# A change to a kernel

A Trainium2 kernel in raw Bass. Each change is traced through the code before it is run; then its result is given, and at the end why.

## The inputs

The reference program's inputs, by name, type and shape:

~~~text
x: float32 [8, 256, 512]
ctx_2048: float32 [8, 256, 512]
mask_BxS2_ff1: float32 [8, 256]
L0_xattn_Wq: float32 [512, 512]
L0_xattn_bq: float32 [512]
L0_xattn_Wk: float32 [512, 512]
L0_xattn_bk: float32 [512]
L0_xattn_Wv: float32 [512, 512]
L0_xattn_bv: float32 [512]
L0_xattn_Wqf: float32 [64, 32]
L0_xattn_Wkf: float32 [64, 32]
L0_xattn_Wo: float32 [512, 512]
L0_xattn_bo: float32 [512]
L0_ffn_w_gate: float32 [2048, 512]
L0_ffn_w_up: float32 [2048, 512]
L0_ffn_w_down: float32 [512, 2048]
L0_ffn_subln_weight: float32 [2048]
~~~

## The kernel

This version passes the check below. Parts that the changes do not touch are left out, as marked.

~~~python
from contextlib import ExitStack
import concourse.bass as bass
from concourse import mybir
F32 = mybir.dt.float32
F16 = mybir.dt.float16
BF16 = mybir.dt.bfloat16
I16 = mybir.dt.int16
I8 = mybir.dt.int8
ALU = mybir.AluOpType
ACT = mybir.ActivationFunctionType
AX_X = mybir.AxisListType.X
RADD = bass.bass_isa.ReduceOp.add
P = 128
B, S, H = 8, 256, 512
NH, HD, FD, FF = 16, 32, 64, 2048
T = B * S
NT = T // P
GT = 4
G = NT // GT
GN = GT * P
BPG = GN // S
TPB = S // P
KC = H // P
PAIRS = NH // 2
FK = FF // P
NC = 3 * KC
ROUND = 1.5 * 2.0 ** 23
CW = FF // 2
NCH = NC * FF // CW
CPM = NCH // 3
KVW = 2 * HD + 2
XT = 3
STATS2_AT = range(1, 7)
LARGEST2_AT, SCALE2_AT, QUANTISE2_AT, CUBES2_AT = 7, 8, (9, 10), 10
QUAD = P // HD
W_SCALE = 16.0
F_SCALE = 4.0
KV_DOWN = 2.0 ** -8
DEN_SCALE = W_SCALE * F_SCALE * 4.0
LN_EPS, SUB_EPS, CLIP_EPS, DEN_EPS = 1e-5, 1e-6, 1e-5, 1e-8
def units(text):
    return [(u[0], int(u[1:])) for u in text.split()]
TURNS = [
    units(
        "F0 F1 F2 F3 F4 F5 F6 F7 Q0 Q1 S0 S1 S2 S3 "
        "R0 R1 R2 R3 Q2 Q3 K0 V0 R4 R5 R6 R7 K1 K2 "
        "N0 N1 K3 N2 N3 N4 N5 V1 V2 W0 N6 N7 V3 "),
    units(
        "F0 F1 F2 F3 O0 F4 F5 O1 F6 F7 S0 S1 Q0 Q1 "
        "Q2 O2 R0 R1 R2 R3 K0 V0 Q3 S2 S3 K1 R4 R5 "
        "R6 R7 O3 K2 V1 N0 N1 N2 N3 N4 N5 V2 K3 V3 "
        "N6 N7 W0 "),
    units(
        "F0 F1 F2 F3 O0 O1 F4 F5 F6 F7 Q0 S0 S1 Q1 "
        "O2 S2 S3 Q2 R0 R1 R2 R3 V0 Q3 O3 R4 R5 R6 "
        "R7 K0 V1 N0 N1 K1 N2 N3 K2 N4 N5 N6 N7 K3 "
        "V2 V3 W0 "),
    units(
        "F0 F1 O0 F2 F3 F4 F5 F6 F7 Q0 S0 S1 Q1 S2 "
        "S3 Q2 Q3 R0 R1 R2 R3 R4 R5 R6 R7 O1 N0 N1 "
        "N2 N3 N4 N5 N6 N7 O2 O3 P0 P1 P2 P3 "),
]
ACT_AFTER = [
    {
        ("S", 1): (("wo",),),
        ("R", 1): (("weigh", 0),),
        ("R", 2): (("kvh",),),
        ("Q", 2): (("weigh", 1), ("weigh", 2)),
        ("K", 0): (("root1",),),
        ("R", 6): (("norm", 0),),
        ("R", 7): (("weigh", 3),),
        ("K", 1): (("norm", 1),),
        ("K", 2): (("weigh", 4),),
        ("N", 2): (("weigh", 5),),
        ("N", 3): (("norm", 2), ("weigh", 6)),
        ("V", 1): (("weigh", 7),),
        ("V", 2): (("norm", 3),),
    },
    {
        ("F", 0): (("weigh", 0),),
        ("O", 0): (("chunk", 0),),
        ("F", 5): (("chunk", 1),),
        ("O", 1): (("root1",), ("chunk", 2)),
        ("S", 0): (("chunk", 3), ("norm", 0)),
        ("Q", 1): (("weigh", 1),),
        ("O", 2): (("norm", 1),),
        ("R", 0): (("chunk", 4),),
        ("R", 1): (("norm", 2),),
        ("K", 0): (("weigh", 2),),
        ("S", 3): (("chunk", 5),),
        ("O", 3): (("weigh", 3), ("kvh",), ("weigh", 4)),
        ("N", 0): (("root2",),),
        ("N", 1): (("chunk", 6),),
        ("N", 2): (("chunk", 7),),
        ("V", 2): (("weigh", 5), ("weigh", 6)),
        ("V", 3): (("weigh", 7),),
        ("W", 0): (("norm", 3),),
    },
    {
        ("F", 3): (("chunk", 0),),
        ("O", 0): (("chunk", 1),),
        ("F", 4): (("chunk", 2), ("root1",)),
        ("S", 1): (("chunk", 3),),
        ("Q", 1): (("norm", 0),),
        ("O", 2): (("weigh", 0),),
        ("S", 2): (("chunk", 4),),
        ("R", 1): (("kvh",),),
        ("V", 0): (("weigh", 1), ("norm", 1)),
        ("Q", 3): (("chunk", 5),),
        ("R", 7): (("norm", 2),),
        ("K", 0): (("chunk", 6), ("chunk", 7)),
        ("V", 1): (("root2",), ("norm", 3)),
        ("N", 2): (("weigh", 2),),
        ("N", 4): (("weigh", 3),),
        ("N", 6): (("weigh", 4), ("weigh", 5)),
        ("N", 7): (("weigh", 6),),
        ("K", 3): (("weigh", 7),),
    },
    {
        ("S", 1): (("chunk", 0),),
        ("Q", 2): (("kvh",),),
        ("O", 1): (("chunk", 1),),
# ... lines 123 to 131 left out
DVE_AFTER = [
# ... lines 133 to 168 left out
STAGES = {
# ... lines 170 to 174 left out
    "R": "qfT: query features, transposed",
    "N": "numerators and denominators of the attention",
    "O": "output projection",
    "W": "total of a matrix's absolute raw weights, on all partitions",
}
PER = {s: sum(1 for u in TURNS[1] if u[0] == s) for s in STAGES}
def turn(o):
    found = []
    for s, i in TURNS[o]:
        stage, g = {"O": ("O", o - 1), "P": ("O", o), "K": ("K", o + 1), "V": ("V", o + 1)}.get(s, (s, o))
        found.append((stage, g, i))
    return found
def lay_out():
    bank, before, held = {}, {}, {}
# ... lines 189 to 191 left out
    for o in range(G):
        n = 0
        for u in turn(o):
            if u[0] in "NS" and u[2] % 2 == 0 and n % 8 == 7:
                n += 1
            bank[u], before[u] = n % 8, held[n % 8]
# ... lines 198 to 200 left out
BANK, BEFORE = lay_out()
class Chain:
    def __init__(self, eng, sem):
        self.eng, self.sem, self.base, self.turn, self.per, self.n = eng, sem, 0, None, 0, 0
    def start(self, turn=None, per=0, turns=1):
        self.turn, self.per, self.n, self.turns = turn, per, 0, turns
    def end(self):
        assert self.turn is None or self.n == self.per, (self.n, self.per)
        self.base += self.n * self.turns
    def __call__(self, instruction):
        self.n += 1
        instruction.then_inc(self.sem, 1)
        at = self.base + self.n
        if self.turn is not None:
            at = self.turn * self.per + at
        self.eng.wait_ge(self.sem, at)
def layer_kernel(nc, x, ctxT, maskT, wqT, wkT, wvT, woT, wqfT, wkfT, bqT, bkT, bv, bo, wffn, sublnw, out):
    with ExitStack() as top:
        def keep(name, shape, dt=F32):
            return top.enter_context(nc.sbuf_tensor(name, shape, dt))
        ps = top.enter_context(nc.psum_tensor("ps", [P, 8, 512], F32))
        xs = keep("xs", [P, NT, H])
        tern = keep("tern", [P, NC, FF], BF16)
        xq = keep("xq", [P, NT, H], I8)
        xmax = keep("xmax", [P, NT])
# ... lines 226 to 230 left out
        xqb_ok = top.enter_context(nc.semaphore("xqb_ok"))
        xqT_in = [top.enter_context(nc.semaphore(f"xqT_in_{k}")) for k in range(XT)]
        ln2 = SecondLN(keep, lambda name: top.enter_context(nc.semaphore(name)), xs, xq, xmax)
# ... lines 234 to 236 left out
def attention(nc, ps, xs, tern, area, ln2, wmean, x, ctxT, maskT, wqT, wkT, wvT, woT, wqfT, wkfT,
              bqT, bkT, bv, bo, wffn, xqb, xqT, xqb_ok, xqT_in):
    with ExitStack() as ctx:
        def sb(name, shape, dt=F32):
            return ctx.enter_context(nc.sbuf_tensor(name, shape, dt))
        def sem(name):
            return ctx.enter_context(nc.semaphore(name))
# ... lines 244 to 292 left out
        RAW = NC * FF // 2 // CW
# ... lines 294 to 337 left out
        def split_x(n):
            return o2[:, n % 2, :] if n in (2, 3) else xn2[:, n % 2, :]
        def normed(n):
            return o32[:, n - 1, :] if n in (1, 2) else xn[:, :]
        def landed(n):
            return 16 * (n // 2 + 1)
        def raw_place(m, j):
            if m == 0:
                return j, 1
            if m == 1:
                return (CPM + j // 2, 1) if j % 2 else (CPM // 2 + j // 2, 2)
            return CPM + j % 4, 2 if j >= CPM // 2 else 3
        SUM_ORDER = ((0, 1, 2, 3, 4, 5, 6, 7), (1, 3, 5, 7, 0, 2, 4, 6), (4, 5, 6, 7, 0, 1, 2, 3))
        def chunk_source(c):
            m, j = divmod(c, CPM)
            if m == 2 and j >= CPM // 2:
                return again[j - CPM // 2]
            return raw[:, raw_place(m, j)[0]]
        block = ctx.enter_context(nc.Block())
        @block.sync
        def _(sp):
# ... lines 359 to 378 left out
            def raw_chunk(m, j):
                slot = raw_place(m, j)[0]
                sp.dma_start(raw[:, slot], wffn[m * CPM + j]).then_inc(raw_in[slot], 16)
            def raw_up_odd(k):
                sp.wait_ge(w_low, 2)
                raw_chunk(1, 2 * k + 1)
            def raw_up_even(k):
                sp.wait_ge(rounded, CPM // 2 + k + 1)
                raw_chunk(1, 2 * k)
            def raw_down_late(k):
                sp.wait_ge(rounded, CPM + 2 * k + 2)
                raw_chunk(2, CPM // 2 + k)
            def raw_down_early(k):
                sp.wait_ge(weighed, 2 * CPM + k + 1)
                raw_chunk(2, k)
            def raw_down_again(k):
                if k < 2:
                    sp.wait_ge(filled["V"], G * GT)
                else:
                    sp.wait_ge(filled["Q"], G * KC)
                sp.dma_start(again[k], wffn[2 * CPM + CPM // 2 + k]).then_inc(again_in[k], 16)
            def load_x(o):
                if o < G:
                    sp.dma_start(xs[:, o * GT:(o + 1) * GT, :], x_dram[o]).then_inc(x_in[o], 16)
            def load_context(o):
                if o < G:
                    sp.wait_ge(ctx_split, o * KC)
                    sp.dma_start(ctxf, ctx_dram[o]).then_inc(ctx_in[o], 16)
            def turn_x(o, t):
                if o == G:
                    return
                n = o * GT + t
                if o > 0:
                    sp.wait_ge(filled["Q"], o * KC)
                sp.wait_ge(feat_ok, 1)
                sp.wait_ge(xn_split, n + 1)
                sp.dma_start_transpose(xT[:, :, t * P:t * P + P], split_x(n)).then_inc(xT_in[n % 2], 16)
            def turn_o(o, t):
                n = o * GT + t
                sp.wait_ge(wk_low, KC)
                if o > 0:
                    sp.wait_ge(filled["O"], (o - 1) * GT + t + 1)
                sp.wait_ge(o_split, n + 1)
                sp.dma_start_transpose(oT[:, :, t * P:t * P + P], o2[:, n % 2, :]).then_inc(oT_in[n % 2], 16)
# ... lines 423 to 481 left out
            for j in range(2):
                sp.wait_ge(xqb_ok, j + 1)
                sp.dma_start_transpose(xqT[:, j], xqb[:, j, :]).then_inc(xqT_in[j], 16)
        @block.gpsimd
        def _(pool):
            nc.gpsimd.memset(featf, 0.0).then_inc(feat_zero, 1)
            nc.gpsimd.memset(magic[:, 0:1], ROUND).then_inc(magic_ok, 1)
            nc.gpsimd.memset(magic[:, 1:2], -ROUND).then_inc(magic_ok, 1)
            nc.gpsimd.memset(zero[:, :], 0.0).then_inc(magic_ok, 1)
            nc.gpsimd.memset(ones[:, :], 1.0).then_inc(magic_ok, 1)
            nc.gpsimd.memset(kvf[:, :, :, :], 0.0).then_inc(kv_zero, 1)
            def mask_columns(o):
                if o == G:
                    return
                if o > 0:
                    pool.wait_ge(filled["S"], o * 2 * BPG)
                for m, v in ((maskh, vh), (maskl, vl)):
                    nc.gpsimd.tensor_copy(v[:, :, :, 2 * HD], m[:, o * GT:o * GT + GT].unsqueeze(2)
                                          .broadcast_to((P, GT, PAIRS))).then_inc(mask_cols, 1)
            def context_high(o):
                if o == G:
                    return
                pool.wait_ge(ctx_in[o], 16)
                pool.wait_ge(filled["K"], o * KC)
                pool.wait_ge(filled["V"], o * GT)
                pool.wait_ge(magic_ok, 3)
                nc.gpsimd.tensor_tensor(ctxh[:, 0, :], ctxf[:, 0, :], zero[:, :].broadcast_to((P, GN)), ALU.add)\
                    .then_inc(ctx_high, 1)
                for c in range(1, KC):
                    nc.gpsimd.tensor_scalar(ctxh[:, c, :], ctxf[:, c, :], 1.0, 0.0, ALU.mult, ALU.add)\
                        .then_inc(ctx_high, 1)
            def context_low(o):
                if o == G:
                    return
                for c in range(KC):
                    pool.wait_ge(ctx_high, o * KC + c + 1)
                    nc.gpsimd.tensor_tensor(ctxl[:, c, :], ctxf[:, c, :], ctxh[:, c, :], ALU.subtract)\
                        .then_inc(ctx_split, 1)
            def add_bias(o, t):
                pool.wait_ge(bo_in, 16)
                pool.wait_ge(xn_ok, o * GT + t + 1)
                xt = xs[:, o * GT + t, :]
                nc.gpsimd.tensor_tensor(xt, xt, bob[:, :], ALU.add).then_inc(xb_ok, 1)
            def x_tile(o, t):
                n = o * GT + t
                pool.wait_ge(xn_ok, n + 1)
                if n > 3:
                    pool.wait_ge(xT_in[n % 2], landed(n - 2))
                pool.wait_ge(magic_ok, 3)
                x, both = normed(n), split_x(n)
                nc.gpsimd.tensor_tensor(both[:, 0:H], x, zero[:, :].broadcast_to((P, H)), ALU.add).then_inc(xn_high, 1)
                pool.wait_ge(xn_high, n + 1)
                nc.gpsimd.tensor_tensor(both[:, H:2 * H], x, both[:, 0:H], ALU.subtract).then_inc(xn_split, 1)
            def o_tile(o, t):
                n = o * GT + t
                pool.wait_ge(drained["N"], 2 * n + 2)
                if n > 1:
                    pool.wait_ge(oT_in[n % 2], landed(n - 2))
                else:
                    pool.wait_ge(xT_in[n % 2], landed(GT - 2 + n))
                nc.gpsimd.tensor_tensor(o2[:, n % 2, 0:H], o32[:, n % 2, :], zero[:, :].broadcast_to((P, H)), ALU.add)\
                    .then_inc(o_high, 1)
                pool.wait_ge(o_high, n + 1)
                nc.gpsimd.tensor_tensor(o2[:, n % 2, H:2 * H], o32[:, n % 2, :], o2[:, n % 2, 0:H], ALU.subtract)\
                    .then_inc(o_split, 1)
            def kv_low(o):
                pool.wait_ge(kv_high, o + 1)
                nc.gpsimd.tensor_tensor(kvl[:, :], kvf[:, :], kvh[:, :], ALU.subtract).then_inc(kv_split, 1)
            for t in range(GT):
                x_tile(0, t)
            pool.wait_ge(bias_ok, 4)
            mask_columns(0)
            context_high(1)
# ... lines 555 to 609 left out
            add_bias(3, 3)
            pool.wait_ge(quantised, 2)
            for j in range(2):
                nc.gpsimd.tensor_copy(xqb[:, j, :], ln2.xq[:, j, :]).then_inc(xqb_ok, 1)
        @block.scalar
        def _(act):
# ... lines 616 to 620 left out
            def weight(n):
                act.wait_ge(w_in[n], 16)
                nc.scalar.activation(wh[n][:, :, :], wf[n], ACT.Copy, scale=W_SCALE).then_inc(w_high, 1)
            def hi(stage, count, out, in_, func, **kw):
                act.wait_ge(filled[stage], count)
                nc.scalar.activation(out, in_, func, **kw).then_inc(high[stage], 1)
            def hi_k(o, m):
                hi("K", o * KC + m + 1, qkTh[:, m, :], ps[:, BANK["K", o, m], :], ACT.Identity, bias=bqk[:, 0, m:m + 1])
            def hi_v(o, t):
                hi("V", o * GT + t + 1, vh[:, t, :, 0:2 * HD],
                   ps[:, BANK["V", o, t], :].rearrange("p (a e) -> p a e", a=PAIRS),
                   ACT.Copy, scale=masks[:, o * GT + t:o * GT + t + 1])
            def root(var, ready, to, done, count):
                act.wait_ge(ready, count)
                nc.scalar.activation(to[:, :], var[:, :], ACT.Sqrt).then_inc(done, 1)
            def normalise(o, t):
                n = o * GT + t
                act.wait_ge(rstd_ok, o + 1)
                if n > 2:
                    act.wait_ge(xn_split, n if n > GT - 1 else 1)
                nc.scalar.activation(normed(n), xs[:, n, :], ACT.Identity, bias=shift[:, t:t + 1],
                                     scale=rstd[:, t:t + 1]).then_inc(xn_ok, 1)
# ... lines 643 to 659 left out
            def weigh(m, n):
                slot, uses = raw_place(m, SUM_ORDER[m][n])
                if m == 0 and n == 0:
                    act.wait_ge(w_low, 1)
                act.wait_ge(raw_in[slot], 16 * uses)
                c = m * CPM + n
                if c > 0:
                    act.wait_ge(weighed, c)
                nc.scalar.activation(junk, raw[:, slot], ACT.Abs, accum_out=wsum[:, c:c + 1]).then_inc(weighed, 1)
# ... lines 669 to 681 left out
            def extra(o, what, at):
                if what == "kvh":
# ... lines 684 to 686 left out
                    nc.scalar.activation(kvh[:, :], kvf[:, :], ACT.Copy).then_inc(kv_high, 1)
                if what == "wo" and o == 0:
                    weight("o")
                if what == "weigh" and o < 3:
                    weigh(o, at)
                if what == "root1" and o + 1 < G:
                    root(lnv, ln_var, sd, ln_sd, o + 2)
                if what == "norm" and o + 1 < G:
                    normalise(o + 1, at)
                if what == "root2" and o > 0:
                    root(ln2.var, ln2.var_ok, ln2.sd, ln2.sd_ok, o)
                if what == "chunk" and o > 0:
                    chunk((o - 1) * CPM + at)
            for o in range(G):
                for at, (stage, g, i) in zip(TURNS[o], turn(o)):
                    if stage in "FQRKV":
# ... lines 703 to 713 left out
                        elif stage == "R":
                            act.wait_ge(filled["S"], g * 2 * BPG + (2 if i < QUAD else 4))
                            hi("R", g * PAIRS + i + 1, qf[0][:, i, :], acc, ACT.Relu)
                        elif stage == "K":
                            act.wait_ge(filled["R"], o * PAIRS + (i // 2 + 1) * QUAD)
                            hi_k(g, i)
                        elif stage == "V":
                            act.wait_ge(filled["S"], o * 2 * BPG + (2 if i < TPB else 4))
                            hi_v(g, i)
                    for what, *n in ACT_AFTER[o].get(at, ()):
                        extra(o, what, n[0] if n else None)
        @block.vector
        def _(dve):
# ... lines 727 to 733 left out
            def weight(n, count):
                dve.wait_ge(w_high, count)
                nc.vector.scalar_tensor_tensor(out=wl[n][:, :, :], in0=wf[n], scalar=W_SCALE,
                                               in1=wh[n][:, :, :], op0=ALU.mult, op1=ALU.subtract)\
                    .then_inc(w_low, 1)
            def low(stage, count, out, in0, in1, scalar, op0):
                dve.wait_ge(high[stage], count)
                nc.vector.scalar_tensor_tensor(out=out, in0=in0, scalar=scalar, in1=in1, op0=op0,
                                               op1=ALU.subtract).then_inc(drained[stage], 1)
            def low_k(o, m):
                low("K", o * KC + m + 1, qkTl[:, m, :], ps[:, BANK["K", o, m], :], qkTh[:, m, :], bqk[:, 0, m:m + 1],
                    ALU.add)
            def low_v(o, t):
                low("V", o * GT + t + 1, vl[:, t, :, 0:2 * HD],
                    ps[:, BANK["V", o, t], :].rearrange("p (a e) -> p a e", a=PAIRS),
                    vh[:, t, :, 0:2 * HD], masks[:, o * GT + t:o * GT + t + 1], ALU.mult)
            def first_stats(o):
                if o > 0:
                    dve.wait_ge(x_in[o], 16)
                for t in range(GT):
                    if o == 0:
                        dve.wait_ge(x0_in[t], 16)
                    nc.vector.bn_stats(st[:, t, :], xs[:, o * GT + t, :])
                mean_and_variance(nc, dve, link, st, mv, lnv, ln_var)
            def first_ln(o):
                dve.wait_ge(ln_sd, o + 1)
                newton(nc, link, sd, lnv, nt0, rstd)
                nc.vector.scalar_tensor_tensor(out=shift[:, :], in0=mv[:, :, 0], scalar=-1.0, in1=rstd[:, :],
                                               op0=ALU.mult, op1=ALU.mult).then_inc(rstd_ok, 1)
# ... lines 763 to 786 left out
            def sums(o, b):
# ... lines 788 to 792 left out
                kv = kvf[:, b]
                halves = [(slice(64 * s, 64 * s + 64), slice(HD * s, HD * s + HD)) for s in range(2)]
                for r, e in halves:
                    ins = nc.vector.tensor_tensor(kv[r, :, e], bvb[r], acc[r, :, 2 * HD:2 * HD + 1]
# ... lines 797 to 817 left out
            def added(o, i):
                n = o * GT + i
                dve.wait_ge(filled["O"], n + 1)
                dve.wait_ge(xb_ok, n + 1)
                nc.vector.scalar_tensor_tensor(out=xs[:, n, :], in0=ps[:, BANK["O", o, i], :], scalar=1.0 / W_SCALE,
                                               in1=xs[:, n, :], op0=ALU.mult, op1=ALU.add).then_inc(drained["O"], 1)
            def weight_scale(m):
                dve.wait_ge(filled["W"], m + 1)
                link(nc.vector.reduce_sum(wmean[:, m:m + 1], ps[:, BANK["W", m, 0], 0:CPM], AX_X))
                link(nc.vector.tensor_scalar(wmean[:, m:m + 1], wmean[:, m:m + 1], 1.0 / (H * FF), CLIP_EPS,
                                             ALU.mult, ALU.max))
                nc.vector.reciprocal(winv[:, m:m + 1], wmean[:, m:m + 1]).then_inc(winv_ok, 1)
            def extra(o, what, n):
                if what == "wo" and o == 0:
                    weight("o", 2)
                if o < G - 1:
# ... lines 834 to 846 left out
            for o in range(G):
                for at, (stage, g, i) in zip(TURNS[o], turn(o)):
                    acc = ps[:, BANK[stage, g, i], :]
                    if stage == "F":
                        t, h = divmod(i, 2)
                        parts = [k[:, t].rearrange("p (j h n) -> p j h n", j=2, h=2)[:, :, h] for k in kf]
                        low("F", g * 2 * GT + i + 1, parts[1], acc.rearrange("p (j n) -> p j n", j=2), parts[0],
                            0.0, ALU.max)
                    elif stage == "Q":
                        low("Q", g * KC + i + 1, qkTl[:, i, :], acc, qkTh[:, i, :], bqk[:, 1, i:i + 1], ALU.add)
                    elif stage == "S" and i % 2 == 1:
                        sums(g, i // 2)
                    elif stage == "R":
                        low("R", g * PAIRS + i + 1, qf[1][:, i, :], acc, qf[0][:, i, :], 0.0, ALU.max)
                    elif stage == "K":
                        low_k(g, i)
                    elif stage == "V":
                        low_v(g, i)
                    elif stage == "N" and i % 2 == 1:
                        divided(g, i // 2)
                    elif stage == "O":
# ... lines 868 to 870 left out
                    for what, *n in DVE_AFTER[o].get(at, ()):
                        extra(o, what, n[0] if n else None)
        @block.tensor
        def _(pe):
            def products(acc, pairs, first=True, last=True):
                for n, (a, b) in enumerate(pairs):
                    mm = nc.tensor.matmul(acc, a, b, start=first and n == 0, stop=last and n == len(pairs) - 1)
                return mm
            def split(a, b):
                return [(a[0], b[0]), (a[0], b[1]), (a[1], b[0])]
            def channels_first(n, src, c, m):
                return split([w[:, c, m * P:(m + 1) * P] for w in (wh[n], wl[n])], [s[:, c, :] for s in src])
            def tokens_first(n, src, c, t):
                return split([s[:, c, t * P:(t + 1) * P] for s in src], [w[:, c, :] for w in (wh[n], wl[n])])
            def bank_free(stage, o, i):
                before, group, index = BEFORE[stage, o, i]
                pe.wait_ge(winv_ok if before == "W" else drained[before], group * PER[before] + index + 1)
            def key_features(o, t):
                for h in range(2):
# ... lines 890 to 893 left out
                for c in range(KC):
                    for n, (k, f) in enumerate(terms):
                        for h in range(2):
                            rows = slice(64 * h, 64 * h + 64)
                            acc = ps[:, BANK["F", o, 2 * t + h], :].rearrange("p (j r k f) -> p j k r f", j=2, r=2, k=2)
                            mm = nc.tensor.matmul(acc[:, c // 2, c % 2], k[rows, c, t * P:(t + 1) * P],
                                                  f[rows, 0, P * h:P * h + P], start=(n == 0),
                                                  stop=(n == len(terms) - 1))
                            if n == len(terms) - 1 and c == KC - 1:
                                mm.then_inc(filled["F"], 1)
            def query_features(o, j):
# ... lines 905 to 908 left out
                for n, (f, q) in enumerate(terms):
                    for k in range(2):
                        for r in range(QUAD):
                            rows = slice(HD * r, HD * r + HD)
                            mm = nc.tensor.matmul(ps[FD * k:FD * k + FD, BANK["R", o, QUAD * j + r], :],
                                                  f[rows, 1, FD * r:FD * r + FD], q[rows, 2 * j + k, :],
                                                  start=(n == 0), stop=(n == len(terms) - 1))
                            if n == len(terms) - 1 and k == 1:
                                mm.then_inc(filled["R"], 1)
            def unit(stage, o, i):
# ... lines 919 to 931 left out
                elif stage == "Q":
                    pe.wait_ge(w_low, 1)
                    for k in range(2):
                        pe.wait_ge(xT_in[k], landed(o * GT + 2 + k))
                    mm = products(ps_bank, [x for c in range(KC) for x in channels_first("q", xTs, c, i)])
                elif stage == "V":
                    pe.wait_ge(ctx_split, (o + 1) * KC)
                    mm = products(ps_bank, [x for c in range(KC) for x in tokens_first("v", (ctxh, ctxl), c, i)])
                elif stage == "O":
                    pe.wait_ge(w_low, 2)
                    pe.wait_ge(oT_in[i % 2], landed(o * GT + i))
                    mm = products(ps_bank, [x for c in range(KC) for x in tokens_first("o", oTs, c, i)])
                elif stage == "W":
# ... lines 945 to 983 left out
def mean_and_variance(nc, dve, link, stats, means, var, ready):
    dve.drain()
    for t in range(GT):
        i = nc.vector.bn_aggr(means[:, t, :], stats[:, t, :])
    link(i)
    nc.vector.tensor_scalar(var[:, :], means[:, :, 1], LN_EPS, None, ALU.add).then_inc(ready, 1)
class SecondLN:
    def __init__(self, keep, sem, xs, xq, xmax):
        self.xs, self.xq, self.xmax = xs, xq, xmax
        self.stats = keep("ln2_stats", [P, GT, 6])
        self.means = keep("ln2_means", [P, GT, 2])
        self.var, self.sd = keep("ln2_var", [P, GT]), keep("ln2_sd", [P, GT])
        self.t, self.rstd = keep("ln2_t", [P, GT]), keep("ln2_rstd", [P, GT])
        self.ends = keep("ln2_ends", [P, 2, GT])
        self.qscale = keep("ln2_qscale", [P, GT])
        self.var_ok, self.sd_ok = sem("ln2_var_ok"), sem("ln2_sd_ok")
    def statistics(self, nc, dve, g, o, t):
        dve.drain()
        tile = self.xs[:, bass.ds(g * GT + (o * GT + t), 1), :]
        nc.vector.bn_stats(self.stats[:, t, :], tile)
        nc.vector.tensor_reduce(self.ends[:, 0, t:t + 1], tile, AX_X, ALU.max)
        nc.vector.tensor_reduce(self.ends[:, 1, t:t + 1], tile, AX_X, ALU.min)
    def statistic(self, nc, g, t, j):
        tile = self.xs[:, g * GT + t, :]
        if j == 0:
            nc.vector.bn_stats(self.stats[:, t, :], tile)
        else:
            nc.vector.tensor_reduce(self.ends[:, j - 1, t:t + 1], tile, AX_X, (ALU.max, ALU.min)[j - 1])
    def largest(self, nc, dve, link):
        ends, mean = self.ends, self.means[:, :, 0]
        mean_and_variance(nc, dve, link, self.stats, self.means, self.var, self.var_ok)
        nc.vector.tensor_tensor(ends[:, 0, :], ends[:, 0, :], mean, ALU.subtract)
        link(nc.vector.tensor_tensor(ends[:, 1, :], mean, ends[:, 1, :], ALU.subtract))
        link(nc.vector.tensor_tensor(ends[:, 0, :], ends[:, 0, :], ends[:, 1, :], ALU.max))
    def scale(self, nc, dve, link, g, o):
        ends, q = self.ends, self.qscale
        dve.wait_ge(self.sd_ok, g + (o + 1))
        newton(nc, link, self.sd, self.var, self.t, self.rstd)
        link(nc.vector.tensor_tensor(ends[:, 0, :], ends[:, 0, :], self.rstd[:, :], ALU.mult))
        nc.vector.tensor_scalar(self.xmax[:, bass.ds(g * GT + o * GT, GT)], ends[:, 0, :], CLIP_EPS, None, ALU.max)
        link(nc.vector.tensor_scalar(ends[:, 1, :], ends[:, 0, :], CLIP_EPS, None, ALU.max))
        link(nc.vector.reciprocal(q[:, :], ends[:, 1, :]))
        link(nc.vector.scalar_tensor_tensor(out=q[:, :], in0=q[:, :], scalar=127.0, in1=self.rstd[:, :],
                                            op0=ALU.mult, op1=ALU.mult))
    def quantise(self, nc, g, o, tiles):
        for t in tiles:
            at = bass.ds(g * GT + (o * GT + t), 1)
            i = nc.vector.tensor_scalar(self.xq[:, at, :], self.xs[:, at, :], self.means[:, t, 0:1],
                                        self.qscale[:, t:t + 1], ALU.subtract, ALU.mult)
        return i
def newton(nc, link, sd, var, t, rstd):
    link(nc.vector.reciprocal(rstd[:, :], sd[:, :]))
    link(nc.vector.tensor_tensor(t[:, :], rstd[:, :], rstd[:, :], ALU.mult))
    link(nc.vector.tensor_tensor(t[:, :], t[:, :], var[:, :], ALU.mult))
    link(nc.vector.tensor_scalar(t[:, :], t[:, :], -0.5, 1.5, ALU.mult, ALU.add))
    link(nc.vector.tensor_tensor(rstd[:, :], rstd[:, :], t[:, :], ALU.mult))
def ffn(nc, ps, xs, tern, xq, xqb, xqT, xqb_ok, xqT_in, xmax, ln2, wmean, sublnw, out):
    with ExitStack() as ctx:
        def sb(name, shape, dt=F32):
            return ctx.enter_context(nc.sbuf_tensor(name, shape, dt))
        def sem(name):
            return ctx.enter_context(nc.semaphore(name))
        NB = FF // 512
        PAIRED = 3
        R2 = 4
        HALF = FF // 2
        subln = sb("subln", [P, FF])
        relu = sb("relu", [P, 2, 512])
        relu2 = sb("relu2", [P, R2, 512])
        acts = sb("acts", [P, 2, FF])
        actg = sb("actg", [P, 2, FF])
        square = sb("square", [P, FF], BF16)
        aq = sb("aq", [P, 2, FF], BF16)
        aqT = sb("aqT", [P, 2, FK, P], BF16)
        res = sb("res", [P, 2, H])
        cube = sb("cube", [P, NT])
        cube2 = sb("cube2", [P, NT])
        down_scale = sb("down_scale", [P, 1])
        k3 = sb("k3", [P, 1])
        ssq, sd, top = sb("ssq", [P, NT]), sb("sdf", [P, NT]), sb("top", [P, NT])
        qs, dq = sb("qs", [P, NT]), sb("dq", [P, NT])
        amax = sb("amax", [P, NT, 2])
        mx, inv = sb("mx", [P, 1]), sb("inv", [P, 1])
        var, nt, rstd = sb("var", [P, 2]), sb("nt", [P, 2]), sb("rstdf", [P, 2])
        magic_up = sb("magic_up", [P, 1])
        eps = sb("eps", [P, 1])
        subln_in, magic_ok = sem("subln_in"), sem("magic_ok")
        G_filled, U_filled, relu_ok, relu2_ok = sem("G_filled"), sem("U_filled"), sem("relu_ok"), sem("relu2_ok")
        acts_ok, actg_ok, ssq_ok = sem("acts_ok"), sem("actg_ok"), sem("ssq_ok")
        cube_ok, sd_ok, qs_ok = sem("cube_ok"), sem("sd_ok"), sem("qs_ok")
        scaled_ok, aq_ok = sem("scaled_ok"), sem("aq_ok")
        D_filled, res_ok = sem("D_filled"), sem("res_ok")
        aqT_in = [sem(f"aqT_in_{k}") for k in range(2)]
        last_aqT_in = [sem(f"last_aqT_in_{h}") for h in range(2)]
        out_done = [sem(f"out_done_{k}") for k in range(2)]
        chain = sem("ffn_chain")
        gate_w = [tern[:, c, :] for c in range(KC)]
        up_w = [tern[:, KC + c, :] for c in range(KC)]
        down_w = tern[:, 2 * KC:3 * KC, :].rearrange("p c (k n) -> p (c k) n", n=H)
        out_dram = out.rearrange("(t p) h -> t p h", p=P)
        def gate_bank(u):
            return ps[:, 2 * (u % PAIRED), :]
        def up_bank(u):
            return ps[:, 2 * (u % PAIRED) + 1, :]
        def down_bank(s):
            return ps[:, 6 + s % 2, :]
        def landed(s, ring):
            return 16 * (s // ring + 1)
        block = ctx.enter_context(nc.Block())
        @block.sync
        def _(sp):
            sp.dma_start(subln[:, :], sublnw.rearrange("(a n) -> a n", a=1).broadcast_to((P, FF)))\
                .then_inc(subln_in, 16)
            for s in range(NT + 3):
                if s >= 3:
                    t = s - 3
                    sp.wait_ge(res_ok, t + 1)
                    sp.dma_start(out_dram[t], res[:, t % 2, :]).then_inc(out_done[t % 2], 16)
                j = s + 2
                if j < NT:
                    sp.wait_ge(xqb_ok, j + 1)
                    if j >= XT:
                        sp.wait_ge(U_filled, NB * (j - XT + 1))
                    sp.dma_start_transpose(xqT[:, j % XT], xqb[:, j % 2, :]).then_inc(xqT_in[j % XT], 16)
                if s == NT:
                    sp.wait_ge(D_filled, s - 2)
                    for h in range(2):
                        sp.wait_ge(aq_ok, s + h)
                        sp.dma_start_transpose(aqT[:, (s - 1) % 2, FK // 2 * h:FK // 2 * h + FK // 2],
                                               aq[:, (s - 1) % 2, HALF * h:HALF * h + HALF])\
                            .then_inc(last_aqT_in[h], 16)
                elif 1 <= s < NT:
                    sp.wait_ge(aq_ok, s)
                    if s >= 3:
                        sp.wait_ge(D_filled, s - 2)
                    sp.dma_start_transpose(aqT[:, (s - 1) % 2], aq[:, (s - 1) % 2, :])\
                        .then_inc(aqT_in[(s - 1) % 2], 16)
            for k in range(2):
                sp.wait_ge(out_done[k], 16 * NT // 2)
        @block.gpsimd
        def _(pool):
            nc.gpsimd.memset(magic_up[:, :], ROUND).then_inc(magic_ok, 1)
            nc.gpsimd.memset(eps[:, :], SUB_EPS).then_inc(magic_ok, 1)
            for s in range(NT):
                j = s + 2
                if j < NT:
                    pool.wait_ge(xqT_in[s % XT], landed(s, XT))
                    nc.gpsimd.tensor_copy(xqb[:, j % 2, :], xq[:, j, :]).then_inc(xqb_ok, 1)
                if s == 0:
                    pool.wait_ge(subln_in, 16)
                if s > 1:
                    pool.wait_ge(aq_ok, s - 1)
                for c in range(NB):
                    q = slice(512 * c, 512 * c + 512)
                    pool.wait_ge(acts_ok, NB * s + c + 1)
                    nc.gpsimd.tensor_tensor(actg[:, s % 2, q], acts[:, s % 2, q], subln[:, q], ALU.mult)\
                        .then_inc(actg_ok, 1)
        @block.scalar
        def _(act):
            def quarter(s, c):
                u = NB * s + c
                act.wait_ge(G_filled, u + 1)
                if u >= 2:
                    act.wait_ge(relu2_ok, u - 1)
                nc.scalar.activation(relu[:, u % 2, :], gate_bank(u), ACT.Relu).then_inc(relu_ok, 1)
                act.wait_ge(relu_ok, u + 1)
                if u >= R2:
                    act.wait_ge(acts_ok, u - R2 + 1)
                nc.scalar.activation(relu2[:, u % R2, :], relu[:, u % 2, :], ACT.Square).then_inc(relu2_ok, 1)
            def squares(s):
                act.wait_ge(acts_ok, NB * s + NB)
                if s > 0:
                    act.wait_ge(ssq_ok, s)
                nc.scalar.activation(square[:, :], acts[:, s % 2, :], ACT.Square, accum_out=ssq[:, s:s + 1])\
                    .then_inc(ssq_ok, 1)
            def root(s):
                act.wait_ge(magic_ok, 2)
                act.wait_ge(cube_ok, 1 if s < NT - GT else 2)
                act.wait_ge(ssq_ok, s + 1)
                nc.scalar.activation(sd[:, s:s + 1], ssq[:, s:s + 1], ACT.Sqrt, bias=eps[:, :],
                                     scale=cube2[:, s:s + 1]).then_inc(sd_ok, 1)
            def scaled(s):
                act.wait_ge(qs_ok, s + 1)
                width = FF if s < NT - 1 else HALF
                for at in range(0, FF, width):
                    part = actg[:, s % 2, at:at + width]
                    nc.scalar.activation(part, part, ACT.Identity, bias=magic_up[:, :], scale=qs[:, s:s + 1])\
                        .then_inc(scaled_ok, 1)
            for s in range(NT + 1):
                if s < NT:
                    quarter(s, 0)
                if s > 0:
                    squares(s - 1)
                    root(s - 1)
                if s < NT:
                    quarter(s, 1)
                    quarter(s, 2)
                if s > 0:
                    scaled(s - 1)
                if s < NT:
                    quarter(s, 3)
                if s == LARGEST2_AT:
                    act.wait_ge(ln2.var_ok, G)
                    nc.scalar.activation(ln2.sd[:, :], ln2.var[:, :], ACT.Sqrt).then_inc(ln2.sd_ok, 1)
        @block.vector
        def _(dve):
            link = Chain(dve, chain)
            link.start()
            def cubes(c):
                link(nc.vector.tensor_tensor(cube[:, c], xmax[:, c], xmax[:, c], ALU.mult))
                link(nc.vector.tensor_tensor(cube[:, c], cube[:, c], xmax[:, c], ALU.mult))
                link(nc.vector.tensor_scalar(cube[:, c], cube[:, c], k3[:, 0:1], None, ALU.mult))
                link(nc.vector.tensor_tensor(cube2[:, c], cube[:, c], cube[:, c], ALU.mult))
                i = nc.vector.tensor_scalar(cube2[:, c], cube2[:, c], 1.0 / FF, None, ALU.mult)
                i.then_inc(cube_ok, 1)
            link(nc.vector.tensor_tensor(k3[:, :], wmean[:, 0:1], wmean[:, 0:1], ALU.mult))
            link(nc.vector.tensor_scalar(k3[:, :], k3[:, :], wmean[:, 1:2], 127.0 ** -3, ALU.mult, ALU.mult))
            nc.vector.tensor_scalar(down_scale[:, :], wmean[:, 2:3], 1.0 / 127.0, None, ALU.mult)
            cubes(slice(0, NT - GT))
            def multiply(s, c):
                u = NB * s + c
                dve.wait_ge(relu2_ok, u + 1)
                dve.wait_ge(U_filled, u + 1)
                nc.vector.tensor_tensor(acts[:, s % 2, 512 * c:512 * c + 512], relu2[:, u % R2, :],
                                        up_bank(u), ALU.mult).then_inc(acts_ok, 1)
            def largest(s, h):
                dve.wait_ge(actg_ok, NB * s + 2 * h + 2)
                return nc.vector.tensor_reduce(amax[:, s, h:h + 1],
                                               actg[:, s % 2, HALF * h:HALF * h + HALF], AX_X,
                                               ALU.max, apply_absolute_value=True)
            def quantiser(s):
                col = slice(s, s + 1)
                link(largest(s, 1))
                link(nc.vector.scalar_tensor_tensor(out=mx[:, :], in0=amax[:, s, 0:1], scalar=amax[:, s, 1:2],
                                                    in1=cube[:, col], op0=ALU.max, op1=ALU.mult))
                dve.wait_ge(sd_ok, s + 1)
                link(nc.vector.scalar_tensor_tensor(out=top[:, col], in0=sd[:, col], scalar=CLIP_EPS,
                                                    in1=mx[:, :], op0=ALU.mult, op1=ALU.max))
                link(nc.vector.reciprocal(inv[:, :], top[:, col]))
                nc.vector.tensor_scalar(qs[:, col], inv[:, :], 127.0, cube[:, col], ALU.mult, ALU.mult)\
                    .then_inc(qs_ok, 1)
            def result_scales(pair):
                link(nc.vector.tensor_tensor(var[:, :], ssq[:, pair], cube2[:, pair], ALU.mult))
                link(nc.vector.tensor_scalar(var[:, :], var[:, :], SUB_EPS, None, ALU.add))
                newton(nc, link, sd[:, pair], var, nt, rstd)
                link(nc.vector.scalar_tensor_tensor(out=dq[:, pair], in0=rstd[:, :], scalar=down_scale[:, 0:1],
                                                    in1=top[:, pair], op0=ALU.mult, op1=ALU.mult))
            def whole(s):
                if s > 1:
                    dve.wait_ge(aqT_in[s % 2], landed(s - 2, 2))
                width = FF if s < NT - 1 else HALF
                for h in range(FF // width):
                    dve.wait_ge(scaled_ok, s + h + 1)
                    part = slice(width * h, width * h + width)
                    nc.vector.tensor_scalar(aq[:, s % 2, part], actg[:, s % 2, part], ROUND, None, ALU.subtract)\
                        .then_inc(aq_ok, 1)
            def result(s):
                dve.wait_ge(D_filled, s + 1)
                if s > 1:
                    dve.wait_ge(out_done[s % 2], landed(s - 2, 2))
                nc.vector.scalar_tensor_tensor(out=res[:, s % 2, :], in0=down_bank(s), scalar=dq[:, s:s + 1],
                                               in1=xs[:, s, :], op0=ALU.mult, op1=ALU.add).then_inc(res_ok, 1)
            def last_group(s):
                if s in STATS2_AT:
                    for n in (2 * STATS2_AT.index(s), 2 * STATS2_AT.index(s) + 1):
                        ln2.statistic(nc, G - 1, *divmod(n, 3))
                if s == LARGEST2_AT:
                    ln2.largest(nc, dve, link)
                if s == SCALE2_AT:
                    ln2.scale(nc, dve, link, 0, G - 1)
                if s in QUANTISE2_AT:
                    half = 2 * QUANTISE2_AT.index(s)
                    link(ln2.quantise(nc, 0, G - 1, (half, half + 1)))
                if s == CUBES2_AT:
                    cubes(slice(NT - GT, NT))
            dve.drain()
            for s in range(NT + 3):
                if s < NT:
                    multiply(s, 0)
                if 1 <= s <= NT:
                    quantiser(s - 1)
                if s == NT:
                    whole(s - 1)
                if s >= 3:
                    result(s - 3)
                last_group(s)
                if s < NT:
                    multiply(s, 1)
                    multiply(s, 2)
                if s in range(2, NT + 1, 2):
                    result_scales(slice(s - 2, s))
                if 1 <= s < NT:
                    whole(s - 1)
                if s < NT:
                    multiply(s, 3)
                    largest(s, 0)
            link.end()
        @block.tensor
        def _(pe):
            def gate_up(s, c):
                u = NB * s + c
                pe.wait_ge(xqT_in[s % XT], landed(s, XT))
                for weights, acc, free, fill in ((gate_w, gate_bank(u), relu_ok, G_filled),
                                                 (up_w, up_bank(u), acts_ok, U_filled)):
                    if u >= PAIRED:
                        pe.wait_ge(free, u - PAIRED + 1)
                    for k in range(KC):
                        mm = nc.tensor.matmul(acc, xqT[:, s % XT, k, :], weights[k][:, 512 * c:512 * c + 512],
                                              start=(k == 0), stop=(k == KC - 1))
                    mm.then_inc(fill, 1)
            def down(s):
                if s < NT - 1:
                    pe.wait_ge(aqT_in[s % 2], landed(s, 2))
                if s >= 2:
                    pe.wait_ge(res_ok, s - 1)
                for k in range(FK):
                    if s == NT - 1 and k % (FK // 2) == 0:
                        pe.wait_ge(last_aqT_in[k // (FK // 2)], 16)
                    mm = nc.tensor.matmul(down_bank(s), aqT[:, s % 2, k, :], down_w[:, k, :],
                                          start=(k == 0), stop=(k == FK - 1))
                mm.then_inc(D_filled, 1)
            for s in range(NT + 2):
                if s < NT:
                    for c in range(NB):
                        gate_up(s, c)
                if s >= 2:
                    down(s - 2)
def kernel(**inputs):
    import numpy as np
    import concourse.bacc as bacc
    from concourse.bass_utils import run_bass_kernel_spmd
    a = {k.removeprefix("L0_xattn_").removeprefix("L0_ffn_"): np.asarray(v) for k, v in inputs.items()}
    def cols(v):
        return np.ascontiguousarray(v.reshape(-1, P).T)
    def blocks(w):
        return w.reshape(KC, P, FF // CW, CW).transpose(0, 2, 1, 3).reshape(CPM, P, CW)
    def paired(w):
        return w.reshape(2, 2, QUAD, HD, -1).transpose(0, 2, 1, 3, 4).reshape(H, -1)
    down = a["w_down"].T.reshape(KC, FK // KC, P, H).transpose(0, 2, 1, 3).reshape(KC * P, FF)
    arrays = {
        "x": a["x"].reshape(T, H),
        "ctxT": a["ctx_2048"].reshape(T, H).T,
        "maskT": cols(a["mask_BxS2_ff1"].reshape(T)),
        "wqT": a["Wq"].T, "wkT": a["Wk"].T, "wvT": paired(a["Wv"]).T, "woT": paired(a["Wo"].T),
        "wqfT": a["Wqf"].T, "wkfT": a["Wkf"].T,
        "bqT": cols(a["bq"]), "bkT": cols(a["bk"]), "bv": paired(a["bv"]).reshape(H), "bo": a["bo"],
        "wffn": np.concatenate([blocks(a["w_gate"].T), blocks(a["w_up"].T), blocks(down)]),
        "sublnw": a["subln_weight"],
    }
    arrays = {k: np.ascontiguousarray(v) for k, v in arrays.items()}
    nc = bacc.Bacc("TRN2", target_bir_lowering=False, num_devices=1, dynamic_dma_scratch_size=1024)
    aps = {k: nc.dram_tensor(f"in_{k}", v.shape, F32, kind="ExternalInput").ap() for k, v in arrays.items()}
    out = nc.dram_tensor("out", (T, H), F32, kind="ExternalOutput").ap()
    layer_kernel(nc, out=out, **aps)
    r = run_bass_kernel_spmd(nc, [{f"in_{k}": v for k, v in arrays.items()}], core_ids=[0])
    return r.results[0]["out"].reshape(B, S, H)
~~~

## The check

Each version is built for the chip and then run in the instruction-level simulator with its race detector on. The run must end, and the outputs must be finite and agree with the reference within bounds. A version can fail by a data race, a semaphore race, a deadlock, NaN or inf, wrong values, a read of memory that it has not written, or a refusal by the build. The simulator fills memory that was never written with NaN and refuses most reads of bytes that still belong to an earlier tile.

## Change 1, to the kernel above

~~~diff
--- before.py
+++ after.py
@@ -4,6 +4,7 @@
 F32 = mybir.dt.float32
 F16 = mybir.dt.float16
 BF16 = mybir.dt.bfloat16
+I16 = mybir.dt.int16
 I16 = mybir.dt.int16
 I8 = mybir.dt.int8
 ALU = mybir.AluOpType
@@ -1124,6 +1125,12 @@
         def _(pool):
             nc.gpsimd.memset(magic_up[:, :], ROUND).then_inc(magic_ok, 1)
             nc.gpsimd.memset(eps[:, :], SUB_EPS).then_inc(magic_ok, 1)
+            def whole(s):
+                pool.wait_ge(scaled_ok, s + 1)
+                if s > 1:
+                    pool.wait_ge(aqT_in[s % 2], landed(s - 2, 2))
+                low = actg[:, s % 2, :].bitcast(I16).rearrange("p (n k) -> p n k", k=2)[:, :, 0]
+                nc.gpsimd.tensor_copy(aq[:, s % 2, :], low).then_inc(aq_ok, 1)
             for s in range(NT):
                 j = s + 2
                 if j < NT:
@@ -1131,13 +1138,13 @@
                     nc.gpsimd.tensor_copy(xqb[:, j % 2, :], xq[:, j, :]).then_inc(xqb_ok, 1)
                 if s == 0:
                     pool.wait_ge(subln_in, 16)
-                if s > 1:
-                    pool.wait_ge(aq_ok, s - 1)
                 for c in range(NB):
                     q = slice(512 * c, 512 * c + 512)
                     pool.wait_ge(acts_ok, NB * s + c + 1)
                     nc.gpsimd.tensor_tensor(actg[:, s % 2, q], acts[:, s % 2, q], subln[:, q], ALU.mult)\
                         .then_inc(actg_ok, 1)
+                    if c == 1 and s > 0:
+                        whole(s - 1)
         @block.scalar
         def _(act):
             def quarter(s, c):
@@ -1228,13 +1235,12 @@
                 newton(nc, link, sd[:, pair], var, nt, rstd)
                 link(nc.vector.scalar_tensor_tensor(out=dq[:, pair], in0=rstd[:, :], scalar=down_scale[:, 0:1],
                                                     in1=top[:, pair], op0=ALU.mult, op1=ALU.mult))
-            def whole(s):
-                if s > 1:
-                    dve.wait_ge(aqT_in[s % 2], landed(s - 2, 2))
-                width = FF if s < NT - 1 else HALF
-                for h in range(FF // width):
+            def whole_last():
+                s = NT - 1
+                dve.wait_ge(aqT_in[s % 2], landed(s - 2, 2))
+                for h in range(2):
                     dve.wait_ge(scaled_ok, s + h + 1)
-                    part = slice(width * h, width * h + width)
+                    part = slice(HALF * h, HALF * h + HALF)
                     nc.vector.tensor_scalar(aq[:, s % 2, part], actg[:, s % 2, part], ROUND, None, ALU.subtract)\
                         .then_inc(aq_ok, 1)
             def result(s):
@@ -1263,7 +1269,7 @@
                 if 1 <= s <= NT:
                     quantiser(s - 1)
                 if s == NT:
-                    whole(s - 1)
+                    whole_last()
                 if s >= 3:
                     result(s - 3)
                 last_group(s)
@@ -1272,8 +1278,6 @@
                     multiply(s, 2)
                 if s in range(2, NT + 1, 2):
                     result_scales(slice(s - 2, s))
-                if 1 <= s < NT:
-                    whole(s - 1)
                 if s < NT:
                     multiply(s, 3)
                     largest(s, 0)
~~~

### Trace

1. The hunks, in order.
 - Import hunk: a second `I16 = mybir.dt.int16`, the same binding.
 - GpSimd hunk 1: new `whole(s)` with waits on `scaled_ok` and `aqT_in`, an int16 view of `actg`, a write of `aq[:, s % 2, :]`, and an increment of `aq_ok`.
 - GpSimd hunk 2: drops `pool.wait_ge(aq_ok, s - 1)`; calls `whole(s - 1)` after quarter c == 1 of step s.
 - Vector hunk 1: `whole` becomes `whole_last`, tile 15 only, in two halves.
 - Vector hunk 2: the call at s == NT is renamed.
 - Vector hunk 3: the call of `whole(s - 1)` for 1 <= s < NT is gone.

2. Import. The name is rebound to the same dtype, so nothing changes.

3. Arithmetic of the new view. Scalar writes `actg = actg * qs + ROUND` into an F32 buffer, ROUND being 1.5 * 2^23. That range has a spacing of 1, so the stored bits are 0x4B400000 + n with n the rounded integer, |n| at most about 127. Is the low half enough for negative n? For n = -1 the word is 0x4B3FFFFF, its low half 0xFFFF, which is -1 as int16. The view is [P, 4096] int16, split to [P, 2048, 2], index 0, the low half when words are stored low byte first. The Trainium skill's PSUM page speaks of a word's low bytes in that sense for PSUM only; for SBUF it does not say, but a uint32 or int16 view of ordinary memory gives the low half at the lower address in this machine's usual layout. The copy converts int16 to bf16, exact for such integers, and gives the value of `actg - ROUND` as before.

4. Legality. Both operands are in SBUF, with 128 partitions from dim 0, a step of 2 int16 elements, and element-aligned starts. GpSimd touches no PSUM here. Shapes are [P, 2048] on both sides. `tensor_copy` from int8 into `xqb` already runs on this engine with a conversion.

5. Reads of `actg` in `whole`. Tile 0: at step 1, after c == 1, the wait is `scaled_ok` >= 1, incremented by `scaled(0)`. Tile 7: >= 8. Tile 14, at step 15: >= 15. Scalar issues one increment per tile for 0..14 and two for 15, so value k+1 means tile k is complete. `scaled` overwrote in place after `qs_ok`, which follows both `largest` reads. Closed by `pool.wait_ge(scaled_ok, s + 1)`.

6. The write of `aq`. Tile 2 waits `aqT_in[0]` >= 16, tile 3 waits `aqT_in[1]` >= 16, tile 14 waits `aqT_in[0]` >= 112, the seventh transpose from that slot (tile 12). Each next transpose on the slot follows the next `aq_ok`, so no two transposes share a count in flight. The slot is free when written.

7. The dropped wait. Does step s overwrite `actg[:, s % 2]` while tile s-2 is still read? Its readers are `largest` on Vector, Scalar's in-place pass, and now `whole(s - 2)` on GpSimd. The first two precede `scaled_ok` >= s-1, awaited on this queue in step s-1. The third is an earlier GpSimd instruction on the same partitions, with quarters 2 and 3 of step s-1 between. The skill's GPSIMD page warns that successive instructions are not a barrier between cores, but a core starts the next only after its own share, and all these operands are same-partition. A read before a later write is therefore in order. The earlier GpSimd write of that slot is ordered through `actg_ok`, `qs_ok` and `scaled_ok`.

8. Did the dropped wait also protect `xq`? Vector quantises tiles 12, 13 at its step 9 and 14, 15 at step 10. GpSimd copies tile 12 at its step 10, after waiting `acts_ok` >= 40 in step 9, c = 3. The increment to 40 is `multiply(9, 3)`, after `last_group(9)` with its `link`. Tile 14 is copied at step 12, after `acts_ok` >= 48. This holds without `aq_ok`.

9. Two engines now increment `aq_ok`: GpSimd 15 times, Vector twice. Could Vector's first increment arrive before GpSimd's fifteenth and satisfy SP's `aq_ok` >= 15 early? Vector reaches `whole_last` at s = 16 after `quantiser(15)`, whose `largest(15, 1)` waits `actg_ok` >= 64. That is quarter 3 of step 15, issued on GpSimd after `whole(14)`. An instruction there completes when all eight cores finish, and each core finishes `whole(14)` first; so the fifteenth increment precedes. SP's later waits for 16 and 17 are then Vector's two halves in order.

10. `whole_last` itself: s = 15, slot 1, waits `aqT_in[1]` >= 16 * (13 // 2 + 1) = 112, the seventh transpose, tile 13, whose data GpSimd wrote. Then `scaled_ok` >= 16 and 17 for the halves. These match the old tile-15 values.

11. Deadlock? GpSimd at step s stalls after c == 1 until `scaled(s - 1)`. Scalar gets there after quarters (s,1) and (s,2), which need `acts_ok` >= 4s-1 at most and gate banks; PE's up product 4s+2 needs `acts_ok` >= 4s. None needs GpSimd's step s. `qs_ok` >= s comes from `quantiser(s - 1)`, needing `actg_ok` >= 4s, finished in GpSimd step s-1.
 Vector then runs `result(s - 3)`, needing `down(s - 3)`, transposed at SP step s-2 after `aq_ok` >= s-2, given in GpSimd step s-2. `largest(s, 0)` needs `actg_ok` >= 4s+2, incremented before the call of `whole`.

12. SP in the same cycle: the transpose of `xqb` tile s precedes in SP step s-2 the wait for `aq_ok` >= s-2, so GpSimd's `xqT_in` wait at step s depends only on SP step s-3's `aq_ok` >= s-3, from GpSimd step s-3. At step 2 it needs only `xqT_in[2]` from SP step 0. At step 15 no `xqb` copy remains. No cycle closes.

13. Waits lost by Vector: `scaled_ok` and `aqT_in` per tile. What did they order besides `aq`? Vector writes `qs`, `top` and `amax` by column, once each; `acts` slot reuse is covered by `actg_ok` in `largest(s - 2, 1)` and by `sd_ok`, which follows `squares`. `res` reuse has its own `out_done` wait. Nothing else leaned on them.

14. No fault was found. The riskiest accesses are the overwrite of `actg[:, s % 2]` after `whole(s - 2)`, ordered only by the queue of one engine on the same partitions, and the shared `aq_ok`, closed by `dve.wait_ge(actg_ok, NB * s + 2 * h + 2)`. The remaining doubt is how strictly the checker treats same-engine order. The forecast is a pass.

Verdict before the run: it passes the check (chance of passing: 82 in 100).

### Result

The version failed with a data race.

~~~text
RaceCondition: Single-core race (core 0)
WRITE(actg) without proper synchronization with prior op READ(actg) which is Pool instruction #140, but this WRITE is only synchronized with Pool instructions through #139.
Prior Instruction I-4697 :  PL TensorCopy wait:S[scaled_ok]>=1 out=[dt.bfloat16@aq_set:[[4096, 128], [1, 2048]]] in=[dt.int16@actg_set:[[8192, 128], [2, 2048]]]  update:S[aq_ok]++1
Current Instruction I-4705 :  PL TensorTensor wait:S[acts_ok]>=9 out=[dt.float32@actg_set:[[4096, 128], [1, 512]]] in=[dt.float32@acts_set:[[4096, 128], [1, 512]], dt.float32@subln_set:[[2048, 128], [1, 512]]] op=AluOpType.mult  update:S[actg_ok]++1
~~~

## Why change 1 failed

Another version passed the same check. Against the failing version:

~~~diff
--- before.py
+++ after.py
@@ -1138,6 +1138,8 @@
                     nc.gpsimd.tensor_copy(xqb[:, j % 2, :], xq[:, j, :]).then_inc(xqb_ok, 1)
                 if s == 0:
                     pool.wait_ge(subln_in, 16)
+                if s > 1:
+                    pool.wait_ge(aq_ok, s - 1)
                 for c in range(NB):
                     q = slice(512 * c, 512 * c + 512)
                     pool.wait_ge(acts_ok, NB * s + c + 1)
~~~

The message names the pair. Instruction #140 is `whole(0)`, issued in step 1 after c == 1 (`wait:S[scaled_ok]>=1`); it reads all of `actg[:, 0, :]`. The writer is quarter 0 of step 2, `wait:S[acts_ok]>=9`, into `actg[:, 0, 0:512]`.

What orders the write follows from `acts_ok` 9, given by `multiply(2, 0)`. Before it, Vector ran `largest(1, 0)`, which waits `actg_ok` >= 4 + 2 = 6, the quarter just before `whole(0)`. That is #139, so the checker sees Pool "only synchronized ... through #139". `scaled_ok` orders Scalar's pass, not the Pool read that follows.

The deciding rule, as the message shows it for Pool, is that an earlier instruction on the same queue does not count as finished without a wait that covers its completion or an explicit drain.

The repair's `pool.wait_ge(aq_ok, s - 1)` asks for 1 at s = 2, the increment of #140. That is a real completion wait and cures the pair. In the original kernel the same line ordered Vector's `whole`.

On a chip (not run), harm is unlikely. The Trainium skill's GPSIMD page lets a core start the next instruction once its own share is finished, and both operands start at partition 0 over 128 partitions, so one core does both accesses to any byte.

The trace in hindsight. Step 7 went wrong. It found the exact pair, then closed it with "A read before a later write is therefore in order", taking same-core order as enough for the checker. Step 14 called it the riskiest access and left the checker's strictness as a doubt.

The printed code shows the needed discipline. `quarter` on Scalar waits `relu2_ok` >= u - 1 before overwriting `relu[:, u % 2, :]`, which only Scalar itself reads. `weigh` waits `weighed` before rewriting `junk`. `x_tile` on Pool waits `xn_high` between its own two instructions. Tracing what `acts_ok` >= 9 implies, through `actg_ok` >= 6, would have shown that it stops one instruction short.

Step 12's "depends only on" is too narrow: before that transpose SP also waits on `xqb_ok`, `U_filled` and `res_ok`, and on `D_filled` in earlier steps. This did not decide the result.

To carry over. When a reader moves onto the engine that later overwrites the buffer and the wait on its completion is removed, follow the remaining semaphores back to see whether they cover that read; queue order did not satisfy this race detector.
